# A change to a kernel

A Trainium2 kernel in raw Bass. Each change is traced through the code before it is run; then its result is given, and at the end why.

## The inputs

From the reference program:

~~~python
kernel_name = 'mk_decoder_postln_d1_seqx_r4_02fa18'
~~~

The reference program's inputs, by name, type and shape:

~~~text
x: float32 [32, 256, 256]
ctx_1024: float32 [32, 77, 256]
L0_attn_qkv_w: float32 [48, 256]
L0_attn_qkv_b: float32 [48]
L0_attn_proj_w: float32 [256, 256]
L0_attn_proj_b: float32 [256]
L0_ffn_bn_gamma: float32 [256]
L0_ffn_bn_beta: float32 [256]
L0_ffn_w_q: float32 [2048, 256]
L0_ffn_keys_p: float32 [8, 64, 2, 128]
L0_ffn_down: float32 [16384, 256]
L0_ffn_up: float32 [16384, 256]
~~~

## The kernel

This version passes the check below. Parts that the changes do not touch are left out, as marked.

~~~python
from contextlib import ExitStack
import concourse.bass as bass
from concourse import mybir
F32 = mybir.dt.float32
I32 = mybir.dt.int32
U32 = mybir.dt.uint32
ALU = mybir.AluOpType
ACT = mybir.ActivationFunctionType
AX = mybir.AxisListType
P = 128
BIG = 1e30
TINY = 1e-30
EPS = 1e-5
def decoder_layer(nc, x, xT, ctx_rows_d, ctx_cols_d, wqkvT_d, bqkv_d, projT_d, projb_d, gamma_d, beta_d, wq_d,
                  keysT_d, table_d, out_d):
    NB, S2, C = ctx_rows_d.shape
    T = x.shape[0] // NB
    NT = T // P
    CC = C // P
    HS = wqkvT_d.shape[1] // 3
    NHEAD = C // HS
    TILES = x.shape[0] // P
    KD, NPH, NK = keysT_d.shape
    NH = NPH // 2
    K = 8
    NE, W2 = table_d.shape
    NG = 4
    RG = (S2 + NG - 1) // NG
    RP = NG * RG
    W = T + 1
    assert NB == P // NG and C == T == 2 * P and W2 == 2 * C and NK == 64 and KD == P and NH == 8
    ctx = ExitStack()
    with ctx:
        def sb(name, shape, dt=F32):
            return ctx.enter_context(nc.sbuf_tensor(name, shape, dt))
        def sem(name):
            return ctx.enter_context(nc.semaphore(name))
        x1_d = nc.dram_tensor("x1_scratch", (x.shape[0], C), F32, kind="Internal").ap()
        x2_d = nc.dram_tensor("x2_scratch", (x.shape[0], C), F32, kind="Internal").ap()
        dist_d = nc.dram_tensor("dist_scratch", (NB, RP * T), F32, kind="Internal").ap()
        bank = [ctx.enter_context(nc.psum_tensor(f"bank{i}", [P, 512], F32)) for i in range(8)]
        ident = sb("ident", [P, P])
        places = sb("places", [P, NK])
        GAP = 32
        gamma = sb("gamma", [P, CC])
        beta = sb("beta", [P, CC])
        keymap = sb("keymap", [P, CC, NPH * NK])
        bn_mv = sb("bn_mv", [P, CC, 2])
        bn_scale = sb("bn_scale", [P, CC])
# ... lines 50 to 110 left out
        up_in = sem("up_in")
        dnT_mm = sem("dnT_mm")
        dnT_ready = sem("dnT_ready")
        xT_mm = sem("xT_mm")
        xn_ready = sem("xn_ready")
        x2T_ready = sem("x2T_ready")
        score_mm = sem("score_mm")
        scores_read = sem("scores_read")
        sel_ready = sem("sel_ready")
        place_ready = sem("place_ready")
        gate_ready = sem("gate_ready")
        valsT_mm = sem("valsT_mm")
        valsT_ready = sem("valsT_ready")
        hot_ready = sem("hot_ready")
        gated_ready = sem("gated_ready")
        a_mm = sem("a_mm")
        coef_ready = sem("coef_ready")
        h_mm = sem("h_mm")
        gel_ready = sem("gel_ready")
        out_mm = sem("out_mm")
        sum3_done = sem("sum3_done")
        var3_ready = sem("var3_ready")
        std3_ready = sem("std3_ready")
        y_ready = sem("y_ready")
        y_out = sem("y_out")
        early = ctx.enter_context(ExitStack())
        ctx_rows = early.enter_context(nc.sbuf_tensor("ctx_rows", [S2, NB, C], F32))
        ctx_norm = early.enter_context(nc.sbuf_tensor("ctx_norm", [RP, NB], F32))
        iota = early.enter_context(nc.sbuf_tensor("iota", [P, T], F32))
        iota_i = early.enter_context(nc.sbuf_tensor("iota_i", [P, T], I32))
        causal = early.enter_context(nc.sbuf_tensor("causal", [P, NT, P], F32))
        wqkv = early.enter_context(nc.sbuf_tensor("wqkv", [P, CC, 2 * GAP + HS], F32))
        bias = early.enter_context(nc.sbuf_tensor("bias", [2 * GAP + HS, 1], F32))
        proj = early.enter_context(nc.sbuf_tensor("proj", [P, C], F32))
        ones = early.enter_context(nc.sbuf_tensor("ones", [P, RP], F32))
        fold = early.enter_context(nc.sbuf_tensor("fold", [P, NB], F32))
        bn = early.enter_context(nc.sbuf_tensor("bn", [P, CC, NB, 6], F32))
        def loop(eng, start, end):
            return nc.Fori(start, end, engines=bass.OrderedEngineSet([eng.engine]), hint_back_edge=True)
        def rest(eng, spare):
            eng.sem_inc(spare, 1)
        def later(b, n):
            return not (isinstance(b, int) and b < n)
        def pipeline(eng, stages, peel, unroll=2, total=NB):
            def step(i, lane):
                for stage, lag, *lanes in stages:
                    if lag is None:
                        stage()
                        continue
                    b = i - lag
                    if not isinstance(b, int) or 0 <= b < total:
                        stage(b, (lane - lag) % (lanes[0] if lanes else 2))
            for i in range(peel):
                step(i, i)
            with loop(eng, 0, (total - peel) // unroll) as j:
                for u in range(unroll):
                    step(j * unroll + (peel + u), peel + u)
            for i in range(total, total + max(lag or 0 for _, lag, *_ in stages)):
                step(i, i)
        def dmas(b, par):
            return 8 * (b - par) + 16
        with ExitStack() as st:
            def sa(name, shape, dt=F32):
                return st.enter_context(nc.sbuf_tensor(name, shape, dt))
# ... lines 175 to 195 left out
            sq_scr = sa("sq_scr", [S2, 8, C])
            ps_qkv, ps_v = bank[0][0:2 * GAP + HS, 0:T], bank[6][:, 0:NT * P].rearrange("p (t d) -> p t d", t=NT)
            ps_wei = bank[1][:, 0:3 * P].rearrange("p (k t) -> p k t", k=3)
            ps_head = bank[2][:, 0:T]
            ps_attn = bank[3][:, :].rearrange("p (t c) -> p t c", t=NT)
            ps_x1T = bank[4][:, :].rearrange("p (c t) -> p c t", c=CC)
            ps_dist = bank[5][0:RP, 0:T]
            block = st.enter_context(nc.Block())
            xb = x.rearrange("(b t p) c -> b p t c", b=NB, t=NT)
# ... lines 205 to 207 left out
            def _(sp):
                def one(ap, b):
                    return ap[bass.ds(b, 1)].rearrange("a p t c -> (a p) t c")
                def load_xT(b, par):
                    if isinstance(b, int) and b == 1:
                        sp.wait_ge(consts, 1)
                        for dst, src in ((projT[:, :], projT_d), (proj[HS:HS + 1, :], projb_d),
                                         (gamma[:, :], gamma_d), (beta[:, :], beta_d)):
                            sp.dma_start(dst, src).then_inc(p_in, 16)
                    if isinstance(b, int) and 2 <= b < 2 + NB // 8:
                        some = slice(8 * (b - 2), 8 * (b - 1))
                        sp.dma_start(ctx_rows[:, some, :], ctx_rows_d[some].rearrange("b s c -> s b c"))\
                            .then_inc(ctx_in[b - 2], 16)
                        sp.dma_start(ctx_cols[:, :, some, :],
                                     ctx_cols_d[:, some].rearrange("(k p) b s -> p k b s", k=CC))\
                            .then_inc(ctx_in[b - 2], 16)
                    if later(b, 2):
                        sp.wait_ge(qkv_mm, b - 1)
                    sp.dma_start(xT_sb[:, par], one(xTb, b)).then_inc(xT_in[par], 16)
                def load_x(b, par):
                    if later(b, 2):
                        sp.wait_ge(sum_done, b - 1)
                    sp.dma_start(x_sb[:, par], one(xb, b)).then_inc(x_in[par], 16)
                def store_x1(b, par):
                    sp.wait_ge(x1_ready, b + 1)
                    sp.dma_start(one(x1b, b), x1_sb[:, par]).then_inc(x1_out[par], 16)
                def store_dist(b, par):
                    sp.wait_ge(root_ready, b + 1)
                    sp.dma_start(dist_d[bass.ds(b, 1)].rearrange("a (i j) -> (a i) j", i=RP),
                                 dist_sb[:, par]).then_inc(dist_out[par], 16)
                for part in range(3):
                    of = slice(HS * part, HS * (part + 1))
                    at = slice(GAP * part, GAP * part + HS)
                    sp.dma_start(wqkv[:, :, at], wqkvT_d[:, of].rearrange("(k p) d -> p k d", k=CC)).then_inc(w_in, 16)
                    sp.dma_start(bias[at, :], bqkv_d[of]).then_inc(w_in, 16)
                pipeline(sp, [(load_xT, 0), (load_x, 5), (store_x1, 7), (store_dist, 10)], 12)
                for par in range(2):
                    sp.wait_ge(x1_out[par], 16 * NB // 2)
                    sp.wait_ge(dist_out[par], 16 * NB // 2)
            @block.gpsimd
            def _(pool):
                pool.memset(wqkv[:, :, HS:GAP], 0.0)
                pool.memset(wqkv[:, :, GAP + HS:2 * GAP], 0.0)
                pool.memset(ones[:, :], 1.0)
                pool.memset(qT[:, :, :], 0.0)
                pool.memset(kT[:, :, :], 0.0)
                pool.memset(vT[:, :, :], 0.0)
                pool.memset(v_sb[:, :, :, :], 0.0)
                pool.memset(proj[:, :], 0.0)
                pool.memset(headT[:, :, :], 1.0)
                pool.memset(ctxm2[:, :, :, :], 0.0)
                pool.memset(ctx_norm[:, :], 0.0)
                pool.memset(eps_col[:, :], EPS)
                pool.memset(ident[:, :], 0.0)
                pool.memset(causal[:, :, :], 1.0)
                pool.iota(iota_i[:, :], [[1, T]], base=0, channel_multiplier=0)
                pool.drain()
                pool.affine_select(out=ident[:, :], in_=ident[:, :], compare_op=ALU.not_equal, fill=1.0, base=0,
                                   pattern=[[-1, P]], channel_multiplier=1)
                pool.affine_select(out=causal[:, :, :], in_=causal[:, :, :], compare_op=ALU.is_ge, fill=0.0,
                                   base=0, pattern=[[0, NT], [1, P]], channel_multiplier=-1)
                pool.drain()
                pool.nop().then_inc(consts, 1)
                def squares(b, par):
                    pool.wait_ge(x1T_ready, b + 1)
                    pool.tensor_tensor(x1sq[:, :, :], x1T[:, par], x1T[:, par], ALU.mult)
                    pool.drain()
                    if later(b, 2):
                        pool.wait_ge(dist_mm, b - 1)
                    pool.tensor_tensor(x1sum[:, par, :], x1sq[:, 0, :], x1sq[:, 1, :], ALU.add).then_inc(sq_ready, 1)
                    pool.drain()
                pipeline(pool, [(squares, 0)], 2)
            @block.tensor
            def _(pe):
                def qkv(b, par):
# ... lines 283 to 285 left out
                    for c in range(CC):
                        mm = pe.matmul(ps_qkv, wqkv[:, c, :], xT_sb[:, par, c, :], start=(c == 0), stop=(c == CC - 1))
                    mm.then_inc(qkv_mm, 1)
                def turn_v(b, par):
                    pe.wait_ge(vT_ready, b + 1)
                    if later(b, 1):
                        pe.wait_ge(v_ready, b)
                    for t in range(NT):
                        mm = pe.transpose(ps_v[:, t, :], vT[:, par, t * P:(t + 1) * P], ident[:, :])
                    mm.then_inc(v_mm, 1)
                def wei(b, par):
                    pe.wait_ge(qk_ready, b + 1)
# ... lines 298 to 312 left out
                def attn(b, par):
# ... lines 314 to 318 left out
                    for t in range(NT):
                        mm = pe.matmul(ps_attn[:, t, :], headT[:, par, t * P:(t + 1) * P], proj[:, :],
                                       start=True, stop=True)
                    mm.then_inc(attn_mm, 1)
                def turn_x1(b, par):
                    pe.wait_ge(x1_ready, b + 1)
                    if later(b, 1):
                        pe.wait_ge(x1T_ready, b)
                    for c in range(CC):
                        for t in range(NT):
                            mm = pe.transpose(ps_x1T[:, c, t * P:(t + 1) * P], x1_sb[:, par, t, c * P:(c + 1) * P],
                                              ident[:, :])
                    mm.then_inc(x1T_mm, 1)
                def dist(b, par):
                    pe.wait_ge(ctxm2_ready, b + 1)
# ... lines 334 to 344 left out
            def _(act):
# ... lines 346 to 368 left out
                def ctx_scale(b, par):
# ... lines 370 to 375 left out
                    act.activation(ctxm2[:, par, :, 0:S2],
                                   ctx_cols[:, :, bass.ds(b, 1), :].rearrange("p k a s -> p k (a s)"),
                                   ACT.Copy, scale=-2.0).then_inc(ctxm2_ready, 1)
                def head(b, par):
                    act.wait_ge(head_mm, b + 1)
# ... lines 381 to 383 left out
                def std(b, par):
                    act.wait_ge(var_ready, b + 1)
                    act.activation(sd1[:, par, :], mv1[:, par, :, 1], ACT.Sqrt, bias=eps_col[:, :])\
                        .then_inc(std_ready, 1)
                def root(b, par):
                    act.wait_ge(dist_ready, b + 1)
                    act.activation(dist_sb[:, par, :], dist_sb[:, par, :], ACT.Sqrt).then_inc(root_ready, 1)
# ... lines 391 to 394 left out
            def _(dve):
# ... lines 396 to 412 left out
                def residual(b, par):
                    dve.wait_ge(attn_mm, b + 1)
                    dve.wait_ge(x_in[par], dmas(b, par))
                    dve.tensor_tensor(y1[:, par], ps_attn, x_sb[:, par], ALU.add).then_inc(sum_done, 1)
                def recip(b, par):
                    dve.wait_ge(std_ready, b + 1)
                    dve.reciprocal(rs1[:, par, :], sd1[:, par, :])
                def settle():
                    dve.drain()
                def stats(b, par):
                    for t in range(NT):
                        dve.bn_stats(out=st1[:, par, t, :], in_=y1[:, par, t, :])
                def aggr(b, par):
                    for t in range(NT):
                        last = dve.bn_aggr(out=mv1[:, par, t, :], in_=st1[:, par, t, :])
                    last.then_inc(var_ready, 1)
                def scale(b, par):
                    if later(b, 2):
                        dve.wait_ge(x1_out[par], dmas(b, par) - 16)
                        dve.wait_ge(x1T_mm, b - 1)
                    for t in range(NT):
                        last = dve.tensor_scalar(x1_sb[:, par, t, :], y1[:, par, t, :], mv1[:, par, t, 0:1],
                                                 rs1[:, par, t:t + 1], ALU.subtract, ALU.mult)
                    last.then_inc(x1_ready, 1)
                def norms(b, par):
                    if isinstance(b, int) and b < NB // 8:
# ... lines 439 to 454 left out
        with ExitStack() as st:
            def sw(name, shape, dt=F32):
                return st.enter_context(nc.sbuf_tensor(name, shape, dt))
# ... lines 458 to 486 left out
            def _(sp):
                for g in range(NG):
                    sp.dma_start(cost[NB * g:NB * (g + 1), :], dist_d[:, RG * T * g:RG * T * (g + 1)])\
                        .then_inc(cost_in[g], 16)
                sp.dma_start(keysT[:, :, :], keysT_d).then_inc(wq_in, 16)
                sp.dma_start(wq_rows[:, :, :], wq_d.rearrange("(g d) c -> d g c", g=NPH)).then_inc(wq_in, 16)
                def one(ap, b):
                    return ap[bass.ds(b, 1)].rearrange("a p t c -> (a p) t c")
                def load(b, par):
                    if later(b, 2):
                        sp.wait_ge(warp_mm, b - 1)
                    sp.dma_start(x1_sb[:, par], one(x1b, b)).then_inc(x1_in[par], 16)
                def store(b, par):
                    sp.wait_ge(x2_ready, b + 1)
                    sp.dma_start(one(x2b, b), x2_sb[:, par]).then_inc(x2_out[par], 16)
                pipeline(sp, [(load, 0), (store, 3)], 6)
                for par in range(2):
                    sp.wait_ge(x2_out[par], 16 * NB // 2)
                for n in range(2):
                    sp.dma_start(x2_tile[:, n], x2_d[n * 2 * P:(n + 1) * 2 * P].rearrange("(a p) c -> p a c", a=2))\
                        .then_inc(x2_in[n], 16)
            @block.gpsimd
            def _(pool):
                pool.memset(acc3[:, :, 0:1], BIG)
                pool.memset(acc[0:NB, 1:W], BIG)
                pool.drain()
                pool.memset(acc[0:NB, 0:1], 0.0)
                pool.drain()
                short = S2 - RG * (NG - 1)
                pool.memset(acc3[P - NB:P, short + 1:, 1:W], BIG)
                pool.memset(best[P - NB:P, short * T:], BIG)
                pool.drain()
                pool.memset(lo_hi[:, :, :], 0.0)
                pool.memset(path[:, :], 0.0)
                pool.drain()
                pool.nop().then_inc(table_init, 1)
            @block.scalar
            def _(act):
                act.wait_ge(keymap_mm, 1)
                for i in range(4):
                    kc = act.activation(keymap[:, i // 2, (i % 2) * 512:(i % 2 + 1) * 512], ps_key[i][:, :], ACT.Copy)
                kc.then_inc(keymap_done, 1)
                act.wait_ge(bounds_mm, 1)
                act.activation(bounds[:, 0, :], ps_bounds[:, 0, :], ACT.Identity, scale=-4.0, bias=ones[0:RP, 0:1])
                act.activation(bounds[:, 1, :], ps_bounds[:, 1, :], ACT.Copy).then_inc(bounds_ready, 1)
                act.wait_ge(bounds_ready, 1)
                def ramps(b, par):
                    if later(b, 2):
                        act.wait_ge(mask_ready, b - 1)
                    rest(act, act_rests)
                    act.activation(ramp[:, par, :], iota[0:S2, :], ACT.Relu, scale=4.0,
                                   bias=bounds[0:S2, 0, bass.ds(b, 1)]).then_inc(ramp_ready, 1)
                def std(b, par):
                    act.wait_ge(var2_ready, b + 1)
                    act.activation(sd2[:, par, :], mv2[:, par, :, 1], ACT.Sqrt, bias=eps_col[:, :])\
                        .then_inc(std2_ready, 1)
                def norm(b, lane):
                    par = lane % 2
                    act.wait_ge(shift2_ready, b + 1)
                    if later(b, 2):
                        act.wait_ge(x2_out[par], dmas(b, par) - 16)
                        act.wait_ge(x2T_mm, b - 1)
                    for t in range(NT):
                        last = act.activation(x2_sb[:, par, t, :], ps_warp[lane][:, t, :], ACT.Identity,
                                              scale=rs2[:, par, t:t + 1], bias=nb2[:, par, t:t + 1])
                    last.then_inc(x2_ready, 1)
                pipeline(act, [(norm, 4, 4), (ramps, 0), (std, 3)], 8, unroll=4)
                act.wait_ge(bnvar_ready, 1)
                act.activation(bn_tmp[:, :], bn_mv[:, :, 1], ACT.Sqrt, bias=eps_col[:, :]).then_inc(bnstd_ready, 1)
            @block.tensor
            def _(pe):
                pe.wait_ge(wq_in, 32)
                for c in range(CC):
                    for g in range(NPH):
                        mm = pe.matmul(ps_key[2 * c + g // NH][:, (g % NH) * NK:(g % NH + 1) * NK],
                                       wq_rows[:, g, c * P:(c + 1) * P], keysT[:, g, :], start=True, stop=True)
                mm.then_inc(keymap_mm, 1)
                pe.wait_ge(path_done, 1)
                for a in range(2):
                    mm = pe.matmul(ps_bounds[:, a, :], lo_hi[:, a, :], fold[:, :], start=True, stop=True)
                mm.then_inc(bounds_mm, 1)
                def warp(b, lane):
                    par = lane % 2
                    pe.wait_ge(mask_ready, b + 1)
                    pe.wait_ge(x1_in[par], dmas(b, par))
                    if later(b, 4):
                        pe.wait_ge(x2_ready, b - 3)
                    for t in range(NT):
                        pe.matmul(ps_warp[lane][:, t, :], mask[:, par, t * P:(t + 1) * P],
                                  ctx_rows[:, bass.ds(b, 1), :].rearrange("s a c -> s (a c)"),
                                  start=True, stop=False)
                        mm = pe.matmul(ps_warp[lane][:, t, :], ident[:, :], x1_sb[:, par, t, :], start=False, stop=True)
                    mm.then_inc(warp_mm, 1)
                def turn(b, par):
                    pe.wait_ge(x2_ready, b + 1)
                    if later(b, 2):
                        pe.wait_ge(bn_done, b - 1)
                    for c in range(CC):
                        for t in range(NT):
                            mm = pe.transpose(ps_x2T[par][:, c, t * P:(t + 1) * P],
                                              x2_sb[:, par, t, c * P:(c + 1) * P], ident[:, :])
                    mm.then_inc(x2T_mm, 1)
                pe.wait_ge(keymap_done, 1)
                pipeline(pe, [(turn, 4), (warp, 1, 4)], 8, unroll=4)
            @block.vector
            def _(dve):
# ... lines 593 to 653 left out
                def stats(b, lane):
                    dve.wait_ge(warp_mm, b + 1)
                    for t in range(NT):
                        dve.bn_stats(out=st2[:, lane % 2, t, :], in_=ps_warp[lane][:, t, :])
                def aggr(b, par):
                    for t in range(NT):
                        last = dve.bn_aggr(out=mv2[:, par, t, :], in_=st2[:, par, t, :])
                    last.then_inc(var2_ready, 1)
                def recip(b, par):
                    dve.wait_ge(std2_ready, b + 1)
                    dve.reciprocal(rs2[:, par, :], sd2[:, par, :])
                def shift(b, par):
                    dve.scalar_tensor_tensor(out=nb2[:, par, :], in0=mv2[:, par, :, 0], scalar=-1.0,
                                             in1=rs2[:, par, :], op0=ALU.mult, op1=ALU.mult)\
                        .then_inc(shift2_ready, 1)
                def chan_stats(b, par):
                    dve.wait_ge(x2T_mm, b + 1)
                    for c in range(CC):
                        last = dve.bn_stats(out=bn[:, c, bass.ds(b, 1), :].rearrange("p a s -> p (a s)"),
                                            in_=ps_x2T[par][:, c, :])
                    last.then_inc(bn_done, 1)
                def settle():
                    dve.drain()
                pipeline(dve, [(recip, 3), (settle, None), (masks, 0), (shift, 3), (chan_stats, 5),
                               (stats, 2, 4), (settle, None), (aggr, 2)], 8, unroll=4)
                dve.drain()
                for c in range(CC):
                    last = dve.bn_aggr(out=bn_mv[:, c, :], in_=bn[:, c, :, :].rearrange("p b s -> p (b s)"))
                last.then_inc(bnvar_ready, 1)
                dve.wait_ge(bnstd_ready, 1)
                dve.reciprocal(bn_scale[:, :], bn_tmp[:, :])
                dve.drain()
                dve.tensor_tensor(bn_scale[:, :], bn_scale[:, :], gamma[:, :], ALU.mult)
                dve.drain()
                dve.tensor_tensor(bn_tmp[:, :], bn_mv[:, :, 0], bn_scale[:, :], ALU.mult)
                dve.drain()
                dve.tensor_tensor(bn_shift[:, :], beta[:, :], bn_tmp[:, :], ALU.subtract).then_inc(norm_ready, 1)
        early.close()
        with ExitStack() as st:
            def se(name, shape, dt=F32):
                return st.enter_context(nc.sbuf_tensor(name, shape, dt))
            HK = NH * K
            GROUPS = TILES // 2
            H2 = P // 2
            NQ = 16
            TQ = P // NQ
            NA = NQ // 2
            LQ = NK // NQ
            SLOTS = 4
            dnT = se("dnT", [P, CC, NK // 2, P])
            up = se("up", [P, NK, C])
            gelh = se("gelh", [P, 2, NK, P])
            hot = se("hot", [P, SLOTS, 2, TQ, NK])
            x2T = se("x2T", [P, 2, CC, 2, P])
            xnT = se("xnT", [P, CC, 2, P])
# ... lines 709 to 714 left out
            pick1 = se("pick1", [P, HK, K])
            pick = pair[:, :, :, :].rearrange("p h a b -> p (h a) b"), pick1[:, :, :]
            vals = se("vals", [P, 3, 2, HK])
            valsT = se("valsT", [P, 2, 3, P])
            st3 = se("st3", [P, 2, 6])
            mv3 = se("mv3", [P, 2, 2])
            sd3 = se("sd3", [P, 2])
            rs3 = se("rs3", [P, 2])
            yo = se("yo", [P, 2, C])
            ps_score = (bank[0], bank[1]), (bank[3], bank[4])
            ps_score1 = (bank[5], bank[6]), (bank[2], bank[7])
            ps_xT = bank[7][:, :].rearrange("p (k n) -> p k n", k=CC)
            ps_vals = bank[2][:, 0:3 * P].rearrange("p (v t) -> p v t", v=3)
            ps_vals0 = bank[5][:, 0:3 * P].rearrange("p (v t) -> p v t", v=3)
            ps_h = [bank[3 + i][:, :].rearrange("p (l m) -> p l m", l=LQ) for i in range(2)]
            ps_a = [bank[5 + i] for i in range(2)]
            ps_out = bank[7][:, 0:C], bank[2][:, 0:C]
            ps_dn = [bank[5 + i][:, :].rearrange("p (k c e) -> p k c e", k=CC, c=2) for i in range(2)]
            dn = gelh[:, 1].rearrange("p (j b) t -> p j (b t)", b=2)
            x2g = x2_d.rearrange("(g a p) c -> g p a c", a=2, p=P)
            resg = x2_d.rearrange("(g m e) c -> g m e c", e=2, m=P)
            outg = out_d.rearrange("(g m e) c -> g m e c", e=2, m=P)
            rows_d = table_d[0:NK * NK].rearrange("(h l) w -> h l w", l=NK)
            by_parity = table_d[0:NK * NK].rearrange("(h j b) w -> b h j w", b=2, j=NK // 2)
            def groups(eng, step):
                for g in range(2):
                    step(g, g)
                with loop(eng, 1, GROUPS // 2 - 1) as j:
                    for par in range(2):
                        step(2 * j + par, par)
                for g in range(GROUPS - 2, GROUPS):
                    step(g, g % 2)
            def half(i):
                return slice(H2 * i, H2 * (i + 1))
            def scores_of(g, a):
                return ps_score1[a] if isinstance(g, int) and g == 1 else ps_score[a]
            def vals_of(g):
                return ps_vals0 if isinstance(g, int) and g == 0 else ps_vals
            def within(g, n):
                return not isinstance(g, int) or g + n < GROUPS
            block = st.enter_context(nc.Block())
            @block.sync
            def _(sp):
                def one(ap, g):
                    return ap[bass.ds(g, 1)].rearrange("g p a c -> (g p) a c")
                def store(g):
                    sp.wait_ge(y_ready, g + 1)
                    sp.dma_start(one(outg, g), yo[:, :, :]).then_inc(y_out, 16)
                def load_res(g):
                    if later(g, 1):
                        sp.wait_ge(y_out, 16 * g)
                    sp.dma_start(yo[:, :, :], one(resg, g)).then_inc(res_in, 16)
                def load_tile(g, par):
                    sp.wait_ge(xT_mm, g - 1)
                    sp.dma_start(x2_tile[:, par], one(x2g, g)).then_inc(x2_in[par], 16)
                for i in range(4):
                    some = slice(8 * i, 8 * (i + 1))
                    for b in range(2):
                        sp.dma_start(dn[half(b), some, :], by_parity[b][:, some, 0:C]).then_inc(dn_in[i], 16)
                for c in range(2):
                    sp.dma_start(up[half(c), :, :], rows_d[:, :, C:2 * C]).then_inc(up_in, 16)
                load_res(0)
                def step(g, par):
                    if within(g, 2):
                        load_tile(g + 2, par)
                    if later(g, 1):
                        store(g - 1)
                        load_res(g)
                groups(sp, step)
                store(GROUPS - 1)
                sp.wait_ge(y_out, 16 * GROUPS)
            @block.gpsimd
            def _(pool):
                def gated(g, par, q):
                    pool.wait_ge(hot_ready, g * NQ + (q + 1))
                    rest(pool, pool_rests)
                    lo = hot[:, q % SLOTS, 1]
                    pool.tensor_tensor(lo, lo, valsT[:, par, 2, TQ * q:TQ * (q + 1), None].to_broadcast([P, TQ, NK]),
                                       ALU.mult).then_inc(gated_ready, 1)
                def step(g, par):
                    for q in range(NQ):
                        gated(g, par, q)
                groups(pool, step)
            @block.tensor
            def _(pe):
                def turn(g, par):
                    pe.wait_ge(x2_in[par], 8 * (g - par) + 16)
                    if later(g, 1):
                        pe.wait_ge(x2T_ready, g)
                        pe.wait_ge(xn_ready, g)
                    if isinstance(g, int) and g == 2:
                        pe.wait_ge(scores_read, 4)
                    if later(g, 3):
                        pe.wait_ge(sum3_done, g - 2)
                    for k in range(CC):
                        for a in range(2):
                            mm = pe.transpose(ps_xT[:, k, a * P:(a + 1) * P], x2_tile[:, par, a, k * P:(k + 1) * P],
                                              ident[:, :])
                    mm.then_inc(xT_mm, 1)
                def score(g, a):
                    pe.wait_ge(xn_ready, g + 1)
                    pe.wait_ge(x2T_ready, g + 1)
                    if later(g, 2):
                        pe.wait_ge(scores_read, 2 * g)
                        pe.wait_ge(gel_ready, g * NQ)
                    for p in range(2):
                        for k in range(CC):
                            mm = pe.matmul(scores_of(g, a)[p][:, :], xnT[:, k, a, :],
                                           keymap[:, k, p * NH * NK:(p + 1) * NH * NK],
                                           start=(k == 0), stop=(k == CC - 1))
                    mm.then_inc(score_mm, 1)
                def turn_vals(g):
                    pe.wait_ge(place_ready, 2 * (g + 1))
                    pe.wait_ge(gate_ready, 2 * (g + 1))
                    if isinstance(g, int) and g < 2:
                        pe.wait_ge(scores_read, 3 + g)
                    if later(g, 1):
                        pe.wait_ge(valsT_ready, g)
                    if later(g, 2):
                        pe.wait_ge(sum3_done, g - 1)
                    for v in range(3):
                        mm = pe.transpose(vals_of(g)[:, v, :], vals[:, v, :, :].rearrange("p a n -> p (a n)"), ident[:, :])
                    mm.then_inc(valsT_mm, 1)
                def hidden(g, par, q):
                    pe.wait_ge(x2T_ready, g + 1)
                    if q < 2:
                        pe.wait_ge(scores_read, 2 * g + 2)
                    if later(g, 1) or q >= 2:
                        pe.wait_ge(gel_ready, g * NQ + (q - 1))
                    for i in range(LQ):
                        lo = LQ * q + i
                        for k in range(CC):
                            for c in range(2):
                                mm = pe.matmul(ps_h[q % 2][half(c), i, :], dnT[:, k, lo // 2, half(lo % 2)], x2T[:, par, k, c, :],
                                               start=(k == 0), stop=(k == CC - 1))
                    mm.then_inc(h_mm, 1)
                def coefs(g, n):
                    pe.wait_ge(gated_ready, g * NQ + 2 * (n + 1))
                    if later(g, 1) or n:
                        pe.wait_ge(coef_ready, g * NA + n)
                    else:
                        pe.wait_ge(scores_read, 3)
                        pe.wait_ge(valsT_ready, 1)
                    rest(pe, pe_rests)
                    for t in range(2 * TQ // 2):
                        for a in range(2):
                            for c in range(2):
                                at = 2 * t + c
                                q = 2 * n + at // TQ
                                mm = pe.matmul(ps_a[a][half(c), t * NK:(t + 1) * NK],
                                               hot[half(a), q % SLOTS, 0, at % TQ, :], hot[half(a), q % SLOTS, 1, at % TQ, :],
                                               start=True, stop=True)
                    mm.then_inc(a_mm, 1)
                def output(g, par):
                    pe.wait_ge(coef_ready, NA * (g + 1))
                    if within(g, 1):
                        pe.wait_ge(valsT_ready, g + 2)
                    if within(g, 2):
                        pe.wait_ge(x2T_ready, g + 3)
                        pe.wait_ge(xn_ready, g + 3)
                    if later(g, 1):
                        pe.wait_ge(sum3_done, g)
                    for lo in range(NK):
                        for c in range(2):
                            mm = pe.matmul(ps_out[c], gelh[half(c), par, lo, :], up[half(c), lo, :],
                                           start=(lo == 0), stop=(lo == NK - 1))
                    mm.then_inc(out_mm, 1)
                turn(0, 0)
                score(0, 0)
                score(0, 1)
                for q in range(NQ):
                    if q % 4 == 0:
                        pe.wait_ge(dn_in[q // 4], 32)
                    if q >= 2:
                        pe.wait_ge(dnT_ready, q - 1)
                    for k in range(CC):
                        for c in range(2):
                            mm = pe.transpose(ps_dn[q % 2][:, k, c, :], dn[:, 2 * q + c, k * P:(k + 1) * P], ident[:, :])
                    mm.then_inc(dnT_mm, 1)
                turn(1, 1)
                pe.wait_ge(dnT_ready, NQ)
                score(1, 0)
                score(1, 1)
                for q in range(NQ):
                    hidden(0, 0, q)
                    if q == 7:
                        turn_vals(0)
                pe.wait_ge(up_in, 32)
                def step(g, par):
                    for n in range(NA):
                        coefs(g, n)
                        if n == 5 and within(g, 1):
                            turn_vals(g + 1)
                            if within(g, 2):
                                turn(g + 2, par)
                        if within(g, 1):
                            hidden(g + 1, 1 - par, 2 * n)
                            hidden(g + 1, 1 - par, 2 * n + 1)
                    if within(g, 2):
                        score(g + 2, 0)
                        score(g + 2, 1)
                    output(g, par)
                groups(pe, step)
            @block.scalar
            def _(act):
                def norm_in(g):
                    act.wait_ge(xT_mm, g + 1)
                    if later(g, 1):
                        act.wait_ge(score_mm, 2 * g)
                    rest(act, act_rests)
                    for k in range(CC):
                        last = act.activation(xnT[:, k, :, :].rearrange("p a t -> p (a t)"), ps_xT[:, k, :], ACT.Identity,
                                              scale=bn_scale[:, k:k + 1], bias=bn_shift[:, k:k + 1])
                    last.then_inc(xn_ready, 1)
                def raw_in(g, par):
                    if later(g, 2):
                        act.wait_ge(h_mm, NQ * (g - 1))
                    rest(act, act_rests)
                    act.activation(x2T[:, par].rearrange("p k c m -> p k m c"),
                                   ps_xT.rearrange("p k (m c) -> p k m c", c=2), ACT.Copy).then_inc(x2T_ready, 1)
                def gates(g, a):
                    act.wait_ge(sel_ready, 2 * g + (a + 1))
                    if later(g, 1):
                        act.wait_ge(valsT_mm, g)
                    rest(act, act_rests)
                    act.activation(vals[:, 2, a, :], sel[:, :, :].rearrange("p h k -> p (h k)"), ACT.Sigmoid)\
                        .then_inc(gate_ready, 1)
                def vals_cols(g, par):
                    act.wait_ge(valsT_mm, g + 1)
                    rest(act, act_rests)
                    act.activation(valsT[:, par], vals_of(g), ACT.Copy).then_inc(valsT_ready, 1)
                def gelu(g, par, q):
                    act.wait_ge(h_mm, g * NQ + (q + 1))
                    rest(act, act_rests)
                    act.activation(gelh[:, par, LQ * q:LQ * (q + 1), :], ps_h[q % 2], ACT.Gelu).then_inc(gel_ready, 1)
                def std(g):
                    act.wait_ge(var3_ready, g + 1)
                    rest(act, act_rests)
                    act.activation(sd3[:, :], mv3[:, :, 1], ACT.Sqrt, bias=eps_col[:, :]).then_inc(std3_ready, 1)
                act.wait_ge(norm_ready, 1)
                norm_in(0)
                raw_in(0, 0)
                for q in range(NQ):
                    act.wait_ge(dnT_mm, q + 1)
                    act.activation(dnT[:, :, 2 * q:2 * q + 2, :], ps_dn[q % 2], ACT.Copy).then_inc(dnT_ready, 1)
                norm_in(1)
                raw_in(1, 1)
                gates(0, 0)
                for q in range(NQ):
                    if q == 3:
                        gates(0, 1)
                    if q == 8:
                        vals_cols(0, 0)
                    if q == 10:
                        gates(1, 0)
                    gelu(0, 0, q)
                gates(1, 1)
                def step(g, par):
                    for q in range(NQ):
                        if q == 10:
                            if within(g, 1):
                                vals_cols(g + 1, 1 - par)
                            if within(g, 2):
                                norm_in(g + 2)
                                raw_in(g + 2, par)
                        if within(g, 1):
                            gelu(g + 1, 1 - par, q)
                        if q == 3 and later(g, 1):
                            std(g - 1)
                    if within(g, 2):
                        gates(g + 2, 0)
                        gates(g + 2, 1)
                groups(act, step)
                std(GROUPS - 1)
            @block.vector
            def _(dve):
                def route(g, a):
                    dve.wait_ge(score_mm, 2 * g + (a + 1))
                    rest(dve, dve_rests)
                    for p in range(2):
                        for h in range(NH):
                            dve.max(out=top[:, p, h, :], in_=scores_of(g, a)[p][:, h * NK:(h + 1) * NK])
                    dve.drain()
                    for p in range(2):
                        for h in range(NH):
                            last = dve.max_index(out=top_i[:, p, h, :], in_max=top[:, p, h, :],
                                                 in_values=scores_of(g, a)[p][:, h * NK:(h + 1) * NK])
                    last.then_inc(scores_read, 1)
                    dve.tensor_tensor(pair[:, :], top[:, 0, :, :, None].to_broadcast([P, NH, K, K]),
                                      top[:, 1, :, None, :].to_broadcast([P, NH, K, K]), ALU.add)
                    dve.drain()
                    if later(g, 1) or a:
                        dve.wait_ge(gate_ready, 2 * g + a)
                        rest(dve, dve_rests)
                    for h in range(NH):
                        last = dve.max(out=sel[:, h, :], in_=pair[:, h, :, :].rearrange("p a b -> p (a b)"))
                    last.then_inc(sel_ready, 1)
                    dve.drain()
                    for h in range(NH):
                        dve.max_index(out=sel_i[:, h, :], in_max=sel[:, h, :],
                                      in_values=pair[:, h, :, :].rearrange("p a b -> p (a b)"))
                    dve.drain()
                    flat_i = sel_i[:, :, :].rearrange("p h k -> p (h k)")
                    dve.tensor_scalar(half_i[:, 0, :], flat_i, 3, None, ALU.logical_shift_right)
                    dve.tensor_scalar(half_i[:, 1, :], flat_i, K - 1, None, ALU.bitwise_and)
                    dve.drain()
                    for p in range(2):
                        dve.tensor_tensor(pick[p], half_i[:, p, :, None].to_broadcast([P, HK, K]),
                                          places[:, None, 0:K].to_broadcast([P, HK, K]), ALU.is_equal)
                    dve.drain()
                    for p in range(2):
                        by_head = pick[p].rearrange("p (h k) j -> p h k j", h=NH)
                        dve.tensor_tensor(by_head, by_head, top_i[:, p, :, None, :].to_broadcast([P, NH, K, K]), ALU.mult)
                    dve.drain()
                    if later(g, 1):
                        dve.wait_ge(valsT_mm, g)
                        rest(dve, dve_rests)
                    for p in range(2):
                        last = dve.tensor_reduce(vals[:, p, a, :], pick[p], AX.X, ALU.add)
                    last.then_inc(place_ready, 1)
                    dve.drain()
                def hots(g, par, q):
                    if q == 0:
                        dve.wait_ge(valsT_ready, g + 1)
                    if later(g, 1) or q >= SLOTS:
                        dve.wait_ge(a_mm, g * NA + (q - SLOTS) // 2 + 1)
                    rest(dve, dve_rests)
                    dve.tensor_tensor(hot[:, q % SLOTS], places[:, None, None, :].to_broadcast([P, 2, TQ, NK]),
                                      valsT[:, par, 0:2, TQ * q:TQ * (q + 1), None].to_broadcast([P, 2, TQ, NK]),
                                      ALU.is_equal).then_inc(hot_ready, 1)
                def coefs(g, par, n):
                    if n == 0:
                        dve.wait_ge(gel_ready, NQ * (g + 1))
                    dve.wait_ge(a_mm, g * NA + (n + 1))
                    rest(dve, dve_rests)
                    for a in range(2):
                        some = gelh[:, par, :, H2 * a + TQ * n:H2 * a + TQ * (n + 1)]
                        last = dve.tensor_tensor(some, ps_a[a][:, :].rearrange("p (t l) -> p l t", l=NK), some, ALU.mult)
                    last.then_inc(coef_ready, 1)
                def norm(g):
                    dve.wait_ge(out_mm, g + 1)
                    dve.wait_ge(res_in, 16 * (g + 1))
                    for e in range(2):
                        last = dve.tensor_tensor(yo[:, e, :], ps_out[e], yo[:, e, :], ALU.add)
                    last.then_inc(sum3_done, 1)
                    dve.drain()
                    for e in range(2):
                        dve.bn_stats(out=st3[:, e, :], in_=yo[:, e, :])
                    dve.drain()
                    for e in range(2):
                        last = dve.bn_aggr(out=mv3[:, e, :], in_=st3[:, e, :])
                    last.then_inc(var3_ready, 1)
                def scale(g):
                    dve.wait_ge(std3_ready, g + 1)
                    dve.reciprocal(rs3[:, :], sd3[:, :])
                    dve.drain()
                    for e in range(2):
                        last = dve.tensor_scalar(yo[:, e, :], yo[:, e, :], mv3[:, e, 0:1], rs3[:, e:e + 1],
                                                 ALU.subtract, ALU.mult)
                    last.then_inc(y_ready, 1)
                route(0, 0)
                route(0, 1)
                route(1, 0)
                for q in range(SLOTS):
                    hots(0, 0, q)
                route(1, 1)
                def step(g, par):
                    for n in range(NA):
                        coefs(g, par, n)
                        if n == 0 and later(g, 1):
                            norm(g - 1)
                        if n == 3 and later(g, 1):
                            scale(g - 1)
                        for q in (2 * n + SLOTS, 2 * n + SLOTS + 1):
                            if q < NQ:
                                hots(g, par, q)
                            elif within(g, 1):
                                hots(g + 1, 1 - par, q - NQ)
                    if within(g, 2):
                        route(g + 2, 0)
                        route(g + 2, 1)
                groups(dve, step)
                norm(GROUPS - 1)
                scale(GROUPS - 1)
def kernel(x, ctx_1024, L0_attn_qkv_w, L0_attn_qkv_b, L0_attn_proj_w, L0_attn_proj_b, L0_ffn_bn_gamma,
           L0_ffn_bn_beta, L0_ffn_w_q, L0_ffn_keys_p, L0_ffn_down, L0_ffn_up):
    import numpy as np
    import concourse.bacc as bacc
    from concourse import mybir
    from concourse.bass_utils import run_bass_kernel_spmd as run
    B, T, C = x.shape
    a = lambda v: np.ascontiguousarray(np.asarray(v))
    x, ctx_1024 = a(x), a(ctx_1024)
    hs = L0_attn_qkv_w.shape[0] // 3
# ... lines 1109 to 1127 left out
    for name, v in ins.items():
        arrays[f"in_{name}"] = v
        args.append(nc.dram_tensor(f"in_{name}", v.shape, mybir.dt.from_np(v.dtype), kind="ExternalInput").ap())
    args.append(nc.dram_tensor("out_y", (B * T, C), mybir.dt.float32, kind="ExternalOutput").ap())
# ... lines 1132 to 1135 left out
~~~

## The check

Each version is built for the chip and then run in the instruction-level simulator with its race detector on. The run must end, and the outputs must be finite and agree with the reference within bounds. A version can fail by a data race, a semaphore race, a deadlock, NaN or inf, wrong values, a read of memory that it has not written, or a refusal by the build. The simulator fills memory that was never written with NaN and refuses most reads of bytes that still belong to an earlier tile.

## Change 1, to the kernel above

~~~diff
--- before.py
+++ after.py
@@ -123,6 +123,7 @@
         valsT_ready = sem("valsT_ready")
         hot_ready = sem("hot_ready")
         gated_ready = sem("gated_ready")
+        gated_last = sem("gated_last")
         a_mm = sem("a_mm")
         coef_ready = sem("coef_ready")
         h_mm = sem("h_mm")
@@ -727,7 +728,7 @@
             ps_vals = bank[2][:, 0:3 * P].rearrange("p (v t) -> p v t", v=3)
             ps_vals0 = bank[5][:, 0:3 * P].rearrange("p (v t) -> p v t", v=3)
             ps_h = [bank[3 + i][:, :].rearrange("p (l m) -> p l m", l=LQ) for i in range(2)]
-            ps_a = [bank[5 + i] for i in range(2)]
+            ps_a = [(bank[5], bank[6]), (bank[0], bank[1])]
             ps_out = bank[7][:, 0:C], bank[2][:, 0:C]
             ps_dn = [bank[5 + i][:, :].rearrange("p (k c e) -> p k c e", k=CC, c=2) for i in range(2)]
             dn = gelh[:, 1].rearrange("p (j b) t -> p j (b t)", b=2)
@@ -786,14 +787,15 @@
             @block.gpsimd
             def _(pool):
                 def gated(g, par, q):
-                    pool.wait_ge(hot_ready, g * NQ + (q + 1))
+                    pool.wait_ge(hot_ready, g * 12 + (3 * (q // 4) + q % 4 + 1))
                     rest(pool, pool_rests)
                     lo = hot[:, q % SLOTS, 1]
                     pool.tensor_tensor(lo, lo, valsT[:, par, 2, TQ * q:TQ * (q + 1), None].to_broadcast([P, TQ, NK]),
                                        ALU.mult).then_inc(gated_ready, 1)
                 def step(g, par):
                     for q in range(NQ):
-                        gated(g, par, q)
+                        if q % 4 < 3:
+                            gated(g, par, q)
                 groups(pool, step)
             @block.tensor
             def _(pe):
@@ -816,7 +818,10 @@
                     pe.wait_ge(x2T_ready, g + 1)
                     if later(g, 2):
                         pe.wait_ge(scores_read, 2 * g)
-                        pe.wait_ge(gel_ready, g * NQ)
+                        if a:
+                            pe.wait_ge(gel_ready, g * NQ)
+                        else:
+                            pe.wait_ge(coef_ready, NA * (g - 1))
                     for p in range(2):
                         for k in range(CC):
                             mm = pe.matmul(scores_of(g, a)[p][:, :], xnT[:, k, a, :],
@@ -849,9 +854,14 @@
                                                start=(k == 0), stop=(k == CC - 1))
                     mm.then_inc(h_mm, 1)
                 def coefs(g, n):
-                    pe.wait_ge(gated_ready, g * NQ + 2 * (n + 1))
-                    if later(g, 1) or n:
-                        pe.wait_ge(coef_ready, g * NA + n)
+                    pe.wait_ge(gated_ready, g * 12 + 3 * (n // 2) + 2 + n % 2)
+                    if n % 2:
+                        pe.wait_ge(gated_last, g * 4 + (n // 2 + 1))
+                    if n >= 2:
+                        pe.wait_ge(coef_ready, g * NA + (n - 1))
+                    elif later(g, 1):
+                        pe.wait_ge(coef_ready, g * NA + (n - 1))
+                        pe.wait_ge(scores_read, 2 * g + (3 if within(g, 1) else 2))
                     else:
                         pe.wait_ge(scores_read, 3)
                         pe.wait_ge(valsT_ready, 1)
@@ -861,7 +871,7 @@
                             for c in range(2):
                                 at = 2 * t + c
                                 q = 2 * n + at // TQ
-                                mm = pe.matmul(ps_a[a][half(c), t * NK:(t + 1) * NK],
+                                mm = pe.matmul(ps_a[n % 2][a][half(c), t * NK:(t + 1) * NK],
                                                hot[half(a), q % SLOTS, 0, at % TQ, :], hot[half(a), q % SLOTS, 1, at % TQ, :],
                                                start=True, stop=True)
                     mm.then_inc(a_mm, 1)
@@ -901,15 +911,16 @@
                         turn_vals(0)
                 pe.wait_ge(up_in, 32)
                 def step(g, par):
-                    for n in range(NA):
-                        coefs(g, n)
-                        if n == 5 and within(g, 1):
+                    for m in range(NA // 2):
+                        coefs(g, 2 * m)
+                        coefs(g, 2 * m + 1)
+                        if m == 2 and within(g, 1):
                             turn_vals(g + 1)
                             if within(g, 2):
                                 turn(g + 2, par)
                         if within(g, 1):
-                            hidden(g + 1, 1 - par, 2 * n)
-                            hidden(g + 1, 1 - par, 2 * n + 1)
+                            for q in range(4 * m, 4 * m + 4):
+                                hidden(g + 1, 1 - par, q)
                     if within(g, 2):
                         score(g + 2, 0)
                         score(g + 2, 1)
@@ -971,7 +982,7 @@
                 gates(1, 1)
                 def step(g, par):
                     for q in range(NQ):
-                        if q == 10:
+                        if q == 8:
                             if within(g, 1):
                                 vals_cols(g + 1, 1 - par)
                             if within(g, 2):
@@ -1039,9 +1050,16 @@
                     if later(g, 1) or q >= SLOTS:
                         dve.wait_ge(a_mm, g * NA + (q - SLOTS) // 2 + 1)
                     rest(dve, dve_rests)
-                    dve.tensor_tensor(hot[:, q % SLOTS], places[:, None, None, :].to_broadcast([P, 2, TQ, NK]),
+                    both = dve.tensor_tensor(hot[:, q % SLOTS], places[:, None, None, :].to_broadcast([P, 2, TQ, NK]),
                                       valsT[:, par, 0:2, TQ * q:TQ * (q + 1), None].to_broadcast([P, 2, TQ, NK]),
-                                      ALU.is_equal).then_inc(hot_ready, 1)
+                                      ALU.is_equal)
+                    if q % 4 < 3:
+                        both.then_inc(hot_ready, 1)
+                    else:
+                        dve.drain()
+                        lo = hot[:, q % SLOTS, 1]
+                        dve.tensor_tensor(lo, lo, valsT[:, par, 2, TQ * q:TQ * (q + 1), None].to_broadcast([P, TQ, NK]),
+                                          ALU.mult).then_inc(gated_last, 1)
                 def coefs(g, par, n):
                     if n == 0:
                         dve.wait_ge(gel_ready, NQ * (g + 1))
@@ -1049,7 +1067,7 @@
                     rest(dve, dve_rests)
                     for a in range(2):
                         some = gelh[:, par, :, H2 * a + TQ * n:H2 * a + TQ * (n + 1)]
-                        last = dve.tensor_tensor(some, ps_a[a][:, :].rearrange("p (t l) -> p l t", l=NK), some, ALU.mult)
+                        last = dve.tensor_tensor(some, ps_a[n % 2][a][:, :].rearrange("p (t l) -> p l t", l=NK), some, ALU.mult)
                     last.then_inc(coef_ready, 1)
                 def norm(g):
                     dve.wait_ge(out_mm, g + 1)
@@ -1079,17 +1097,18 @@
                     hots(0, 0, q)
                 route(1, 1)
                 def step(g, par):
-                    for n in range(NA):
-                        coefs(g, par, n)
-                        if n == 0 and later(g, 1):
-                            norm(g - 1)
-                        if n == 3 and later(g, 1):
-                            scale(g - 1)
-                        for q in (2 * n + SLOTS, 2 * n + SLOTS + 1):
+                    for m in range(NA // 2):
+                        for q in range(4 * m + SLOTS, 4 * m + SLOTS + 4):
                             if q < NQ:
                                 hots(g, par, q)
                             elif within(g, 1):
                                 hots(g + 1, 1 - par, q - NQ)
+                        coefs(g, par, 2 * m)
+                        coefs(g, par, 2 * m + 1)
+                        if m == 0 and later(g, 1):
+                            norm(g - 1)
+                        if m == 1 and later(g, 1):
+                            scale(g - 1)
                     if within(g, 2):
                         route(g + 2, 0)
                         route(g + 2, 1)
~~~

### Trace

1. The diff, hunk by hunk.
- A new semaphore, `gated_last`.
- `ps_a` becomes two pairs: banks 5, 6 for even n and banks 0, 1 for odd n.
- Pool: `gated` runs for q%4 of 0, 1, 2 only, with `hot_ready` counted at 12 per group.
- PE `score`: for a=0 the `gel_ready` wait is replaced by `coef_ready >= NA*(g-1)`.
- PE `coefs`: new waits on `gated_ready`, `gated_last`, `coef_ready`, `scores_read`; output goes to `ps_a[n % 2]`.
- PE `step`: two `coefs`, then four `hidden`; `turn_vals` and `turn` move to m==2.
- ACT `step`: `vals_cols`, `norm_in`, `raw_in` move from q==10 to q==8.
- DVE `hots`: for q%4==3 the gate multiply runs on DVE, after a drain, incrementing `gated_last`.
- DVE `coefs` reads the new pair; DVE `step` issues four `hots`, then two `coefs`, with `norm` at m=0 and `scale` at m=1.

2. Counts of the split work. Per group DVE increments `hot_ready` for q=0,1,2,4,5,6,8,9,10,12,13,14, which is 12. Pool waits `g * 12 + (3 * (q // 4) + q % 4 + 1)`: q=0 gives 1, q=2 gives 3, q=4 gives 4, q=14 gives 12. Each equals that item's own increment. PE waits `gated_ready` of 2 at n=0, 3 at n=1, 5 at n=2 and 12 at n=7. For n=0 that covers q=0,1. For n=1 it covers q=2, and q=3 comes from `gated_last >= 1`. For n=7, q=14 is the twelfth and q=15 is `gated_last` 4. `gated_last` has a single incrementer, DVE, so no increment from elsewhere can meet the wait.

3. Is the in-place multiply on DVE safe? `both` writes both halves of slot 3, `dve.drain()` follows, then `lo` is read, multiplied and written. The Trainium skill's Vector page warns that same-engine read-after-write is not safe without a fence; the drain stands between the two. `lo` and `valsT` are SBUF tensors starting at partition 0, so both inputs share a quadrant, and `ALU.mult` with a broadcast operand is already the shape used on Pool. `valsT[:, par, 2]` is written by `vals_cols` with the rest of `valsT[:, par]`, and `hots` at q=0 waits `valsT_ready, g + 1`. The increment on the second instruction also covers `hot[:, 3, 0]`, which was drained.

4. When are slots overwritten? `hots` waits `a_mm >= g*8 + (q-4)//2 + 1`: q=4,5 give 1, q=6,7 give 2, q=15 gives 6. Slot 3 at q=7 needs PE's n=1 finished, which read q=2,3. For the next group, q=0 gives 8(g+1)-1, covering n=6 (q=12,13), and q=3 gives 8(g+1), covering n=7. Pool's use of slots 0 to 2 is ordered before through PE's `gated_ready` wait.

5. Does PE overwrite a `ps_a` pair still being read? At n>=2 the wait is `coef_ready >= 8g + n-1`, so DVE has finished 0..n-2, and n-2 was the last user of the pair. At n=0 of a later group, 8g-1 covers n=6 of g-1; at n=1, 8g covers n=7. At g=0 the `else` branch waits `scores_read` 3 and `valsT_ready` 1: banks 5, 6 held `ps_score1[0]` of group 1, released by the third route, and `ps_vals0`; banks 0, 1 held group 0's a=0 scores, released at count 1. `ps_dn` on 5, 6 is closed by PE's earlier `pe.wait_ge(dnT_ready, NQ)`.

6. Do banks 0, 1 collide with scores? PE step g-1 ends with `score(g+1, 0)` into banks 0, 1. `coefs(g, 1)` then writes them. `route(g+1, 0)` makes `scores_read` 2g+3, exactly what n=0 and n=1 wait for when `within(g,1)`; the last group waits 2g+2, the total, for g=31 that is 64. In the other direction, `score(g+2, 0)` waits `coef_ready >= 8(g+1)`, after DVE's final read of banks 0, 1 in group g. For a=1, banks 3, 4 belong to `ps_h`, and the `gel_ready` wait remains there. Dropping it for a=0 removes no protection of banks 0, 1. `xnT` is still guarded by `xn_ready`.

7. Could the new order stall? Take a middle group. PE runs n=0,1; n=1 needs `gated_last` 4g+1, given by `hots(g,3)` in DVE's previous step. DVE m=0 issues q=4..7, needing `a_mm` 8g+1 and 8g+2, both available before PE needs any `coef_ready` of this group. Then DVE's `coefs` 0, 1 release PE's n=2, 3. At m=2, PE's n=5 needs `coef_ready` 8g+4, which DVE m=1 gives.

8. DVE m=3 is tighter: `hots(g+1, 0)` waits `valsT_ready` g+2 before `coefs(g,6)`. That needs PE `turn_vals(g+1)`, issued after n=5, and ACT's `vals_cols` at q==8. ACT reaches q==8 after gelus 0..7, which need hidden 0..7, issued by PE at m=0 and 1. ACT's `norm_in(g+2)` needs `turn(g+2)`, issued before hidden 8. Had ACT kept q==10, PE could still have issued hidden 8 and 9; q==8 is also consistent, since nothing in `turn_vals` or `turn` waits on gelu 8. PE's n=6 needs `coef_ready` 8g+5, given at DVE m=2, so no cycle appears. DVE's q=2,3 of g+1 need `a_mm` 8(g+1), and PE's n=7 depends only on 8g+6 and q=14,15, both issued at m=2.

9. Other moved waits. `norm(g-1)` at DVE m=0 needs `out_mm` g, from the end of PE step g-1; that output needs `coef_ready` 8g, already issued by DVE. `std(g-1)` on ACT after gelu 3 needs `norm(g-1)`; PE's hidden 0..3 at m=0 do not need it. `scale` at m=1 then gets `std3_ready`. `turn_vals(g+1)` and `turn(g+2)` wait `sum3_done` g, available from m=0. At the ends, g=0 skips `norm`, and g=31 skips the `hots` beyond q=15.

10. Does the earlier `vals_cols(g+1)` overwrite a `valsT` half still in use? It overwrites group g-1's half. It follows PE's n=5 of group g, which waited `gated_ready` and `gated_last` counts of group g, so every Pool and DVE read of group g-1 is behind it. `raw_in(g+2)` waits `h_mm` 16(g+1), the end of hidden(g), and `norm_in(g+2)` waits `score_mm` 2(g+2), the last read of `xnT`.

11. No SBUF or PSUM allocation grows; one semaphore is added, and the Trainium skill gives 256 per core. The names in the left-out parts are not touched here. The values multiplied and summed are unchanged.

12. No fault is found. The riskiest access is PE's odd `coefs` writing banks 0, 1, which `score(g+1, 0)` used just before; `pe.wait_ge(scores_read, 2 * g + (3 if within(g, 1) else 2))` closes it, and `coef_ready` in `score` closes the reverse. The forecast is a pass.

Verdict before the run: it passes the check (chance of passing: 90 in 100).

### Result

The version passed the check. It also gave the right result on a Trainium2 chip.

## Why change 1 passed

A near version failed with a data race:

~~~text
PsumBankConflict: PSUM bank conflict (core 0): PE WRITE(bank0) and the earlier DVE READ(bank0) both use PSUM bank 0, partitions 0-31, and nothing orders them: the earlier instruction is DVE instruction #1260 and engine PE is only synchronized with DVE instructions through #1236.
Prior Instruction I-8907 : DVE MaxIndex out=[dt.uint32@top_i_set+56:[[128, 128], [1, 8]]] in=[dt.float32@top_set+56:[[128, 128], [1, 8]], dt.float32@bank0_set+448:[[512, 128], [1, 64]]] 
[cut]
~~~

From that version to this one:

~~~diff
--- before.py
+++ after.py
@@ -862,5 +862,5 @@
                     elif later(g, 1):
                         pe.wait_ge(coef_ready, g * NA + (n - 1))
-                        pe.wait_ge(scores_read, 2 * g + 2)
+                        pe.wait_ge(scores_read, 2 * g + (3 if within(g, 1) else 2))
                     else:
                         pe.wait_ge(scores_read, 3)
~~~

The weakest spot is the new odd pair in `ps_a = [(bank[5], bank[6]), (bank[0], bank[1])]`. Banks 0 and 1 are also `ps_score[0]`. PE runs `score(g + 2, 0)` at the end of a step, then enters the next step and writes those banks in `coefs` with n=1, while DVE may still be in the route that reads the scores.

Each route increments `scores_read` once, so `route(g, 1)` brings it to 2g+2 and `route(g+1, 0)` to 2g+3. For g=1, bank 0 is free only at 5. The passing line `pe.wait_ge(scores_read, 2 * g + (3 if within(g, 1) else 2))` asks exactly that. In the last group no further route exists, so it asks 2·31+2=64, the final count.

The near version waited for 2g+2, one route short. No other wait of `coefs` at n=0 or 1 covers it: the `hot` and `coef_ready` counts come from DVE work issued before that route. The message fits: a DVE MaxIndex on bank0, #1260, is unordered, with PE synchronized only through #1236. The PE instruction is cut; likely it is the n=1 matmul.

The rule is the Trainium skill's PSUM page: engines must be ordered by bank and quadrant. The message applies it. In the kernel before the change `ps_a` used banks 5 and 6 only. The reverse direction is held by `pe.wait_ge(coef_ready, NA * (g - 1))`.

The trace in hindsight. Step 6 decided it: it put `route(g+1, 0)` at 2g+3 and named the wait that asks for it, and step 12 picked the same access as the riskiest. The recount of 12 `hot_ready` increments per group, of `a_mm` 8(g+1)-1 at q=0, of `coef_ready` 8g+5 at n=6, and of 64 for the last group agrees with the code. The result settles that the stall order of steps 7 to 9 does not hang, in the simulator and in the chip run. No step rested on a left-out line.

To carry over. When a second PSUM pair is borrowed from another phase of the same loop, number the increments of the reader that last uses those banks and check that the new writer waits for at least that one, including the first and last groups.
